# A change to a kernel

A Trainium2 kernel in raw Bass. Each change is traced through the code before it is run; then its result is given, and at the end why.

## The inputs

From the reference program:

~~~python
kernel_name = 'mk_decoder_postln_d1_seqx_r4_3a9f37'
~~~

The reference program's inputs, by name, type and shape:

~~~text
x: float32 [4, 512, 512]
ctx_2048: float32 [4, 512, 512]
L0_attn_Wq: float32 [512, 512]
L0_attn_Wkv_down: float32 [512, 128]
L0_attn_Wk_up: float32 [128, 512]
L0_attn_Wv_up: float32 [128, 512]
L0_xattn_W_qkv: float32 [1536, 512]
L0_xattn_W_o: float32 [512, 512]
L0_xattn_beta_q: float32 []
L0_xattn_beta_k: float32 []
L0_xattn_gate: float32 []
L0_xattn_log_tau: float32 []
L0_ffn_Wg: float32 [8, 512, 512]
L0_ffn_Wu: float32 [8, 512, 512]
L0_ffn_Wd: float32 [8, 512, 512]
L0_ffn_Ga: float32 [2, 512, 64]
L0_ffn_Gb: float32 [2, 64, 512]
L0_ffn_Ua: float32 [2, 512, 64]
L0_ffn_Ub: float32 [2, 64, 512]
L0_ffn_Da: float32 [2, 512, 64]
L0_ffn_Db: float32 [2, 64, 512]
L0_ffn_Wr: float32 [512, 8]
L0_ffn_temperature: float32 [1]
~~~

## The kernel

This version passes the check below. Parts that the changes do not touch are left out, as marked.

~~~python
import math
from contextlib import ExitStack
import numpy as np
import concourse.bass as bass
from concourse import mybir
from concourse.alu_op_type import AluOpType as ALU
ACT = mybir.ActivationFunctionType
AX = mybir.AxisListType.X
F32 = mybir.dt.float32
F16 = mybir.dt.float16
BF16 = mybir.dt.bfloat16
P = 128
B, S, D = 4, 512, 512
H, HD, NOPE = 16, 32, 8
ROPE = HD - NOPE
# ... lines 16 to 19 left out
TT = S // P
DT = D // P
FT = F // P
N = B * S
# ... lines 24 to 27 left out
SW = 64.0
# ... lines 29 to 33 left out
G = 4
TRI = sum((i + 1) * P for i in range(TT))
OFF = {4: 0, 3: 512, 1: 896, 2: 1024}
A_NEXT = ("xT", "c", "row", "rope", "rhi", "rlo", "v", "cat0", "bqn", "maxn", "mTn")
A_KIND = {"mTn": "mT"}
A_PER = {"xT": DT, "c": 1, "row": 2 * TT, "v": TT, "cat0": 2 * TT, "cat1": 2 * TT, "mT": H // G, "pv": H}
A_BANK = {"xT": (6, 7, 6, 7),
          "cat1": (6, 7, 6, 7, 7, 7, 6, 6),
          "row": (6, 7, 7, 7, 6, 7, 6, 7),
# ... lines 43 to 46 left out
          "cat0": (6, 7, 6, 6, 7, 7, 7, 6),
          "mTn": (6,)}
def steps(text):
    return [(k, int(i)) for k, i in (word.split(".") for word in text.split())]
A_PE = steps("""
    xT.0 xT.1 bk.0 bq.5 cat1.0 cat1.1 xT.2 xT.3 bk.1 cat1.2 bq.6 cat1.3 row.0 cat1.4 bk.2 cat1.5 c.0 pv.0 bq.7
    cat1.6 row.1 bk.3 cat1.7 row.2 mT.1 bq.8 pv.1 v.0 row.3 bk.4 bq.9 pv.2 row.4 bq.10 v.1 pv.3 bq.11 bk.5 v.2
    row.5 bq.12 row.6 bk.6 mT.2 pv.4 bq.13 row.7 bk.7 cat0.0 bq.14 cat0.1 pv.5 bk.8 cat0.2 pv.6 cat0.3 bk.9
    cat0.4 bq.15 pv.7 cat0.5 bk.10 pv.8 cat0.6 cat0.7 bk.11 mT.3 pv.9 bqn.0 bk.12 pv.10 bqn.1 bk.13 pv.11 bk.14
    pv.12 bqn.2 bk.15 pv.13 bqn.3 v.3 pv.14 mTn.0 bqn.4 pv.15
""")
A_ACT = steps("""
    xT.0 xT.1 exp.0 xT.2 xT.3 exp.1 hi.0 hi.1 row.0 exp.2 c.0 pv.0 hi.2 row.1 rhi.0 exp.3 row.2 rhi.1 pv.1 hi.3
    row.3 v.0 exp.4 rhi.2 hi.4 pv.2 row.4 rhi.3 v.1 ln.0 pv.3 v.2 row.5 exp.5 rhi.4 hi.5 row.6 rhi.5 exp.6 pv.4
    hi.6 row.7 exp.7 rhi.6 pv.5 hi.7 exp.8 pv.6 hi.8 rhi.7 exp.9 pv.7 hi.9 exp.10 pv.8 hi.10 exp.11 hi.11 pv.9
    exp.12 pv.10 hi.12 exp.13 pv.11 hi.13 exp.14 pv.12 hi.14 exp.15 pv.13 hi.15 v.3 pv.14 pv.15
""")
A_DVE = steps("""
    xT.0 xT.1 cat1.0 cat1.1 max.5 xT.2 xT.3 cat1.2 res.0 cat1.3 lo.0 cat1.4 max.6 cat1.5 res.1 c.0 lo.1 cat1.6
    max.7 cat1.7 res.2 mT.1 rlo.0 lo.2 max.8 lo.3 rlo.1 v.0 max.9 rlo.2 res.3 max.10 v.1 lo.4 rlo.3 max.11 v.2
    ln.0 max.12 rlo.4 mT.2 lo.5 max.13 lo.6 cat0.0 rlo.5 cat0.1 max.14 cat0.2 lo.7 comb.0 cat0.3 cat0.4 max.15
    lo.8 rlo.6 cat0.5 rlo.7 lo.9 cat0.6 cat0.7 lo.10 mT.3 maxn.0 lo.11 comb.1 lo.12 maxn.1 comb.2 lo.13 maxn.2
    lo.14 maxn.3 v.3 lo.15 mTn.0 maxn.4 comb.3
""")
A_POOL = steps("""
    lo.0 rope.0 lo.1 rope.1 lo.2 rope.2 rope.3 lo.3 rope.4 lo.4 rope.5 lo.5 rope.6 lo.6 rope.7 lo.7 lo.8 lo.9
# ... lines 73 to 89 stand in the diff
def own_part(seq, kinds):
    return [u for u in seq if u[0] not in kinds]
A_FIN = [("res", t) for t in range(TT)] + [("ln", 0)]
def _four(kind, *ts):
# ... lines 94 to 172 left out
    def __init__(self, eng, sem, base=0):
        self.eng, self.sem, self.base, self.n = eng, sem, base, 0
    def link(self, ins, wait=None):
# ... lines 176 to 181 left out
    def passed(self, wait=None):
        (wait or self.eng.wait_ge)(self.sem, self.base + self.n)
def decoder(nc, a):
    ctx = ExitStack()
    def sem(name):
        return ctx.enter_context(nc.semaphore(name))
    def sb(stack, name, shape, dt=F32):
        return stack.enter_context(nc.sbuf_tensor(name, shape, dt))
    with ctx:
        banks = ctx.enter_context(nc.psum_tensor("banks", [P, 8, 512], F32))
        max_ps = banks[:, 0:3, :].rearrange("p b n -> p (b n)")
        st_ps = banks[:, 3:6, :].rearrange("p b n -> p (b n)")
        resid = sb(ctx, "resid", [P, NT, D])
        identf = sb(ctx, "identf", [P, P])
        ident16 = sb(ctx, "ident16", [P, P], F16)
# ... lines 197 to 206 left out
        wr16 = sb(ctx, "wr16", [P, DT, 2 * E], F16)
        temp = sb(ctx, "temp", [P, 2])
        sa = ctx.enter_context(ExitStack())
        x_in = sb(sa, "x_in", [P, TT, D])
        xT = sb(sa, "xT", [P, 2, DT, S], F16)
        cT = sb(sa, "cT", [P, 2, S], F16)
        wq = sb(sa, "wq", [P, 2, DT, D], F16)
        wkvd = sb(sa, "wkvd", [P, 2, DT, LAT], F16)
        wku = sb(sa, "wku", [P, 2, D], F16)
        wvu = sb(sa, "wvu", [P, 2, D], F16)
        rows = sb(sa, "rows", [P, 4, H, HD])
        turn_a = sb(sa, "turn_a", [P, H, ROPE // 2, 2])
        turn_b = sb(sa, "turn_b", [P, H, ROPE // 2, 2])
        cossin = sb(sa, "cossin", [P, 2, TT, ROPE // 2, 2])
        cat = sb(sa, "cat", [P, 2 * TT, H, 3, HD], F16)
        vnext = sb(sa, "vnext", [P, H, TT, 66], F16)
        nm16 = sb(sa, "nm16", [P, TT, P], F16)
        own_small = sb(sa, "own_small", [P, H], F16)
        qcT = sb(sa, "qcT", [P, H, S], F16)
# ... lines 226 to 233 stand in the diff
        mask_kq = sb(sa, "mask_kq", [P, P], BF16)
        rsum = sb(sa, "rsum", [P, G, TT])
        x_res = sb(sa, "x_res", [P, TT, D])
        att = sb(sa, "att", [P, TT, D])
        raw_wq = pf[:, :, :].rearrange("p a n -> p (a n)")[:, 0:DT * D].rearrange("p (t n) -> p t n", t=DT)
        raw_osb = osb[:, :, :, :, :].rearrange("p a h t n -> p (a h t n)")
        raw_kvd = raw_osb[:, 0:DT * LAT].rearrange("p (t n) -> p t n", t=DT)
        raw_ku = raw_osb[:, 512:1024]
# ... lines 242 to 247 stand in the diff
        la_raw = qflat[:, 0:3072].bitcast(F32).rearrange("p (n t r) -> p n t r", n=6, t=4)
        laT = qflat[0:R, 3072:5120].rearrange("p (a h n) -> p a h n", a=2, h=2)
        lb_raw = kflat[:, 0:6144].bitcast(F32).rearrange("p (n d) -> p n d", n=6)
        lb16 = kflat[:, 6144:8192].rearrange("p (a h n) -> p a h n", a=2, h=2)
        sa.close()
# ... lines 253 to 255 left out
        cxT = sb(region, "cxT", [P, 2, DT, 512], F16)
        wqw = sb(region, "wqw", [P, 2, 4, D], F16)
        woT = sb(region, "woT", [P, 2, DT, D], F16)
        kq = sb(region, "kq", [P, 2, DT, 512], F16)
        x1row = sb(region, "x1row", [P, TT, D])
        x1T = sb(region, "x1T", [P, 2, 2, DT, P], F16)
        cw = sb(region, "cw", [P, 2, 4, D], F16)
# ... lines 263 to 269 left out
        attT = sb(region, "attT", [P, 2, 2, 4, P], F16)
        raw_q, raw_o = x1row, tsc
        region.close()
        w16 = [sb(ctx, f"w16_{m}", [P, 2, 2, 7, 2, P], F16) for m in range(2)]
        wd16 = sb(ctx, "wd16", [P, 2, 7, 2, 256], F16)
# ... lines 275 to 279 left out
        mid16 = sb(ctx, "mid16", [P, 3, 2, 7, 512], F16)
        msum = sb(ctx, "msum", [P, 4, 512])
        xc = sb(ctx, "xc", [P, PAIRS, 2, 8, 2, 512], F16)
# ... lines 283 to 293 left out
        own_rows = sem("own_rows")
        w_hi = sem("w_hi")
        w_lo = sem("w_lo")
# ... lines 297 to 299 left out
        a_hi = {k: sem(f"a_{k}_hi") for k in ("xT", "c", "v")}
# ... lines 301 to 310 left out
        exp_done = sem("exp_done")
        p_hi = sem("p_hi")
        p_lo_pool = sem("p_lo_pool")
        p_lo_dve = sem("p_lo_dve")
# ... lines 315 to 338 left out
        b_step = sem("b_step")
        b_var = sem("b_var")
        b_ln = sem("b_ln")
        b_rstd = sem("b_rstd")
# ... lines 343 to 355 stand in the diff
        w_scaled = sem("w16_scaled")
        out_step = sem("out_step")
        xs_hi = sem("xs_hi")
        xs_lo = sem("xs_lo")
        xs_step = sem("xs_step")
        slice_loaded = [sem(f"slice{n}_loaded") for n in range(2)]
# ... lines 362 to 382 left out
        def a_bank(u):
            return banks[:, A_BANK[u[0]][u[1]], :]
# ... lines 385 to 388 left out
        def b_bank(u):
            return banks[:, B_BANK[u[0]][u[1]], :]
# ... lines 391 to 418 left out
        def x_blocks(b, half, cols):
            first = 2 * (b % 2)
            return xc[:, b // 2, half, first:first + 2, :, cols].rearrange("p b k n -> p (b k) n")
# ... lines 422 to 438 left out
        def slice_parts(q):
            e, m, f = SLICES[q]
            if m < 2:
                raw = stage[:, q % 2].rearrange("p (b k h n) -> p h b k n", b=2, k=2, h=2)
                sums = wsum[:, :, :].rearrange("p b (k n) -> p b k n", k=2)
                return [(w16[m][:, f, 1, 0:2], w16[m][:, f, 0, 0:2], raw[:, 0]),
                        (w16[m][:, f, 1, 2], w16[m][:, f, 0, 2], raw[:, 1, 1]),
                        (w16[m][:, f, 1, 3:7], w16[m][:, f, 0, 3:7], sums)]
            raw = stage[:, q % 2].rearrange("p (h n) -> p h n", h=2)
            return [(wd16[:, 1, 0:2, f], wd16[:, 0, 0:2, f], raw[:, :, 0:256]),
                    (wd16[:, 1, 2, f], wd16[:, 0, 2, f], raw[:, 1, 256:512]),
                    (wd16[:, 1, 3:7, f], wd16[:, 0, 3:7, f], wsum[:, :, :])]
        K3 = 3 * HD
# ... lines 452 to 455 left out
        def _(sp):
# ... lines 457 to 459 left out
            sp.dma_start(raw_wq, a["Wq"].rearrange("(t p) n -> p t n", p=P)).then_inc(w_loaded[0], 16)
            sp.dma_start(raw_kvd, a["Wkv"].rearrange("(t p) n -> p t n", p=P)).then_inc(w_loaded[1], 16)
            sp.dma_start(raw_ku, a["Wku"]).then_inc(w_loaded[2], 16)
            sp.dma_start(raw_vu, a["Wvu"]).then_inc(w_loaded[3], 16)
# ... lines 464 to 471 stand in the diff
            sp.dma_start(wr_raw[:, :, :], a["Wr"].rearrange("(t p) e -> p t e", p=P)).then_inc(s_loaded, 16)
            for n, name in enumerate(("gate", "beta_q", "beta_k", "log_tau")):
                sp.dma_start(coef[:, n:n + 1], a[name].partition_broadcast(P)).then_inc(s_loaded, 16)
            sp.dma_start(temp[:, 0:1], a["temperature"].partition_broadcast(P)).then_inc(s_loaded, 16)
            def move_values(b, half):
                heads = slice(half * 8, half * 8 + 8)
                sp.wait_ge(a_ready["pv"], a_upto(b - 1, ("pv", half * 8 + 7)))
                sp.dma_start(vcat[:, heads], vnext[:, heads]).then_inc(v_moved[half], 16)
# ... lines 480 to 486 stand in the diff
            sp.wait_ge(cat_stored, 16)
# ... lines 488 to 494 stand in the diff
            load_x(x_res, 0, res_loaded)
            with sp.Fori(1, B - 1) as b:
                sp.wait_ge(a_ready["xT"], a_upto(b, ("xT", DT - 1)))
# ... lines 498 to 511 left out
            for half in range(2):
                sp.wait_ge(v_moved[half], B * 16 + FREE)
# ... lines 514 to 518 left out
            sp.wait_ge(st_ready, B * H + FREE)
# ... lines 520 to 554 left out
        def _(pool):
# ... lines 556 to 575 left out
                               pattern=[[1, P]], channel_multiplier=-1).then_inc(consts, 1)
            own_row = own_small[K3:K3 + G, :].rearrange("p (g j) -> p g j", j=G)
            pool.wait_ge(consts, 14)
            pool.memset(own_small[K3:K3 + G, :], 0.0).then_inc(own_rows, 1)
# ... lines 580 to 585 stand in the diff
                    if k == "rope":
                        n, t = nxt * (2 * TT) + i, i // 2
                        pool.wait_ge(a_drained["row"], a_upto(nxt, ("row", i)))
                        pool.wait_ge(roped, n * 4 + FREE)
                        pair = rows[:, i % 4, :, NOPE:HD].rearrange("p h (i two) -> p h i two", two=2)
                        for j, dst in ((0, turn_a), (1, turn_b)):
                            cs = cossin[:, j, t].unsqueeze(1).to_broadcast([P, H, ROPE // 2, 2])
                            nc.gpsimd.tensor_tensor(dst[:, :, :, :], pair, cs, ALU.mult).then_inc(roped, 1)
                        pool.wait_ge(roped, n * 4 + (2 + FREE))
                        half = NOPE + ROPE // 2
                        nc.gpsimd.tensor_tensor(rows[:, i % 4, :, NOPE:half], turn_a[:, :, :, 0], turn_a[:, :, :, 1],
                                                ALU.subtract).then_inc(roped, 1)
                        nc.gpsimd.tensor_tensor(rows[:, i % 4, :, half:HD], turn_b[:, :, :, 1], turn_b[:, :, :, 0],
                                                ALU.add).then_inc(roped, 1)
                    elif k == "lo":
                        pool.wait_ge(p_hi, b * H + (i + 1))
                        nc.gpsimd.tensor_tensor(plo[:, i % 2, 0:POOL_COLS], pf[:, i % 2, 0:POOL_COLS],
                                                phi[:, i % 2, 0:POOL_COLS], ALU.subtract).then_inc(p_lo_pool, 1)
# ... lines 604 to 614 left out
            def differences(p, k):
# ... lines 616 to 619 left out
                for j, blk in enumerate((0, 2, 3, 1)):
                    nc.gpsimd.tensor_tensor(xsum[:, j], xc[:, p, 0, blk, k], xc[:, p, 1, blk, k], ALU.add).then_inc(xs_step, 1)
# ... lines 622 to 634 left out
            def slice_blocks(q):
                m = SLICES[q][1]
                if m < 2:
                    raw = stage[:, q % 2].rearrange("p (t h n) -> p t h n", t=4, h=2)
                    a11, a12, a21, a22 = raw[:, 0:2, 0], raw[:, 2:4, 0], raw[:, 0:2, 1], raw[:, 2:4, 1]
                    sums = [wsum[:, j].rearrange("p (k n) -> p k n", k=2) for j in range(4)]
                else:
                    raw = stage[:, q % 2].rearrange("p (h n) -> p h n", h=2)
                    a11, a12, a21, a22 = raw[:, 0, 0:256], raw[:, 0, 256:512], raw[:, 1, 0:256], raw[:, 1, 256:512]
                    sums = [wsum[:, j] for j in range(4)]
                return a11, a12, a21, a22, sums
            def slice_sums(q):
# ... lines 647 to 653 left out
                if SLICES[q][1] < 2:
                    nc.gpsimd.tensor_tensor(s1, a21, a22, ALU.add).then_inc(ws_step, 1)
# ... lines 656 to 667 left out
            def early_lows(q):
                for k, (lo, hi, raw) in enumerate(slice_parts(q)):
                    pool.wait_ge(w_hi2, 3 * q + k + 1)
                    nc.gpsimd.tensor_tensor(lo, raw, hi, ALU.subtract).then_inc(w_early, 1)
# ... lines 672 to 695 left out
        def _(pe):
# ... lines 697 to 705 left out
            def heads(seq, b, nxt, earlier, first=0, end=None):
                for n, (k, i) in enumerate(seq[:end]):
# ... lines 708 to 723 left out
                    elif k == "c":
                        pe.wait_ge(w_lo, 2)
                        pe.wait_ge(a_drained["xT"], a_upto(own, ("xT", DT - 1)))
                        three(bank, lambda x, j: wkvd[:, x, j, :], lambda y, j: xT[:, y, j, :], DT, done)
                    elif k == "row":
                        ts = slice(i // 2 * P, (i // 2 + 1) * P)
                        if i == 0:
                            pe.wait_ge(w_lo, 1)
# ... lines 732 to 734 left out
                        else:
                            if i == 1:
                                pe.wait_ge(w_lo, 4)
# ... lines 738 to 743 left out
                    elif k in ("cat0", "cat1"):
                        pe.wait_ge(cat_lo, own * (2 * TT) + (i + 1 + FREE))
                        out = bank.bitcast(F16)
                        for j in range(8):
                            src = cat[:, i, (k == "cat1") * 8 + j].rearrange("p a n -> p (a n)")
                            mm = nc.tensor.transpose(out[0:K3, j * P:(j + 1) * P], src, ident16[:, :])
                        mm.then_inc(done, 1)
                    elif k in ("bq", "bqn"):
                        pe.wait_ge(max_done, (own * H + i) * 4 + FREE)
                        if k == "bqn" and i == 0:
                            pe.wait_ge(a_drained["cat0"], a_upto(own, ("cat0", 2 * TT - 1)))
                        if k == "bq" and i == 8:
                            pe.wait_ge(a_drained["cat1"], a_upto(own, ("cat1", 2 * TT - 1)))
                        for t in range(TT):
                            w = (t + 1) * P
                            o = OFF[t + 1]
                            nc.tensor.matmul(max_ps[:, o:o + w], qcT[0:K3, i, t * P:(t + 1) * P], kcT[0:K3, i, 0:w],
# ... lines 761 to 764 left out
                    elif k in ("mT", "mTn"):
                        pe.wait_ge(nm_ready, own * (H // G) + (i + 1 + FREE))
                        out = bank.bitcast(F16)
# ... lines 768 to 770 left out
                    elif k == "bk":
                        if i == 0:
                            pe.wait_ge(own_rows, 3)
                        if i % G == 0:
                            pe.wait_ge(a_drained["mT"], a_upto(own, ("mT", i // G)))
                        pe.wait_ge(exp_done, own * H + (i + FREE))
                        for t in range(TT):
                            w = S - t * P
                            o = OFF[TT - t]
                            nc.tensor.matmul(st_ps[:, o:o + w], kcT[0:K3 + G, i, t * P:(t + 1) * P],
                                             qcT[0:K3 + G, i, t * P:S], start=True, stop=False)
                            mm = nc.tensor.matmul(st_ps[:, o:o + P], identb[:, :], mask_kq[:, :], start=False, stop=True)
                        mm.then_inc(st_ready, 1)
                    elif k == "pv":
                        pe.wait_ge(p_lo_pool, own * H + (i + 1 + FREE))
                        pe.wait_ge(p_lo_dve, own * H + (i + 1 + FREE))
                        if i % 8 == 0:
                            pe.wait_ge(v_moved[i // 8], own * 16 + (16 + FREE))
                        for q in range(TT):
                            out = bank[:, q * 65:(q + 1) * 65]
                            for t in range(q + 1):
                                o = OFF[TT - t] + (q - t) * P
                                for x, w in enumerate((phi, plo)):
                                    mm = nc.tensor.matmul(out, w[:, i % 2, o:o + P], vcat[:, i, t, 0:65],
# ... lines 795 to 801 stand in the diff
                    mm = nc.tensor.transpose(banks[0:R, 4 + n % 2, t * P:(t + 1) * P], la_raw[:, n, t, :], identf[:, :])
                mm.then_inc(la_turned, 1)
            def low_rank(n):
                pe.wait_ge(lora_lo, 2 * (n + 1))
# ... lines 806 to 812 stand in the diff
                    turn_factor(u[1])
                elif u[0] == "fold":
                    low_rank(u[1])
                else:
# ... lines 817 to 823 stand in the diff
            pe.wait_ge(a_drained["mT"], a_upto(0, ("mT", 0)))
            with pe.Fori(0, B - 1) as b:
                heads(A_PE, b, b + 1, A_PE)
            heads(own_part(A_PE, A_NEXT), B - 1, B, A_PE)
            pe.wait_ge(max_done, B * H * 4 + FREE)
            pe.wait_ge(exp_done, B * H + FREE)
# ... lines 830 to 906 left out
            def product(out, l, r, k, start, stop):
# ... lines 908 to 945 left out
        def _(act):
            def scaled(out, in_, scale):
                return nc.scalar.activation(out, in_, ACT.Copy, scale=scale)
            act.wait_ge(consts, 14)
            def heads(seq, b, nxt):
                for k, i in seq:
# ... lines 952 to 954 left out
                    if k in ("xT", "c", "row", "v", "pv"):
                        act.wait_ge(a_ready[k], a_upto(own, u))
                    if k == "xT":
                        if i == 0:
                            act.wait_ge(a_ready["row"], a_upto(own - 1, ("row", 2 * TT - 2)))
                        scaled(xT[:, 0, i, :], a_bank(u), SX).then_inc(a_hi[k], 1)
                    elif k == "c":
                        act.wait_ge(a_ready["v"], a_upto(own - 1, ("v", TT - 1)))
                        scaled(cT[:, 0, :], a_bank(u), 1.0 / SW).then_inc(a_hi[k], 1)
                    elif k == "row":
                        act.wait_ge(cat_lo, own * (2 * TT) + (i - 3 + FREE))
                        scaled(rows[:, i % 4], a_bank(u).rearrange("p (h n) -> p h n", h=H), SQ / (SX * SW))\
                            .then_inc(a_drained[k], 1)
                    elif k == "v":
# ... lines 969 to 971 left out
                        scaled(vnext[:, :, i, 0:HD], a_bank(u).rearrange("p (h n) -> p h n", h=H), SV / (SX * SW))\
                            .then_inc(a_hi[k], 1)
                    elif k == "rhi":
# ... lines 975 to 977 left out
                        scaled(dst, rows[:, i % 4].unsqueeze(2).to_broadcast([P, H, 2, HD]), 1.0).then_inc(cat_hi, 1)
                    elif k == "exp":
                        g = own * H + i
# ... lines 981 to 983 left out
                        nc.scalar.activation(pf[:, i % 2, :], st_ps[:, 0:TRI], ACT.Exp,
                                             scale=1.0 / (SQ * SQ * math.sqrt(HD))).then_inc(exp_done, 1)
                    elif k == "hi":
                        g = own * H + i
                        act.wait_ge(exp_done, g + (1 + FREE))
                        act.wait_ge(a_ready["pv"], g + (FREE - 1))
                        scaled(phi[:, i % 2, :], pf[:, i % 2, :], 1.0).then_inc(p_hi, 1)
                    elif k == "pv":
                        if i % G == 0:
                            act.wait_ge(comb_done, own * (H // G) + (i // G - 1 + FREE))
                        scaled(osb[:, i // G % 2, i % G], a_bank(u)[:, 0:TT * 65].rearrange("p (t n) -> p t n", t=TT), 1.0)\
# ... lines 995 to 998 left out
                        act.wait_ge(ln_done, was + 1)
                        nc.scalar.activation(rstd[:, 0:TT], lnv[:, 0:TT], ACT.Exp, scale=-0.5).then_inc(rstd_ready, 1)
            heads(next_part(A_ACT, A_NEXT)[:DT], None, 0)
            for n, (w, raw) in enumerate(((wq, raw_wq), (wkvd, raw_kvd), (wku, raw_ku), (wvu, raw_vu))):
# ... lines 1003 to 1023 stand in the diff
            last = own_part(A_ACT, A_NEXT)
            at = last.index(("hi", 13))
            heads(last[:at], B - 1, None)
            act.wait_ge(bq_loaded, 16)
            scaled(wqw[:, 0], raw_q[:, :, :], SW).then_inc(bw_hi, 1)
# ... lines 1029 to 1032 left out
            scaled(wr16[:, :, 0:E], wr_raw[:, :, :], SW).then_inc(wr_step, 1)
            def slice_scaled(q):
                act.wait_ge(slice_loaded[q % 2], 32 * (q // 2 + 1))
                scaled(stage[:, q % 2], stage[:, q % 2], SW).then_inc(w_scaled, 1)
            def slice_high(q):
                scale = SW
# ... lines 1039 to 1043 left out
                for k, (lo, hi, raw) in enumerate(slice_parts(q)):
                    if k == 2:
                        act.wait_ge(ws_step, 4 * (q + 1))
                    scaled(hi, raw, scale).then_inc(w_hi2, 1)
            def differences_high(p, k):
                act.wait_ge(xs_step, (2 * p + k + 1) * 8)
                scaled(xc[:, p, 0, 4:8, k], xsum[:, :, :], 1.0).then_inc(xs_hi, 1)
            def cross(seq, b, nxt):
                for k, t in seq:
                    u = (k, t)
                    own = nxt if k in B_NEXT else b
                    if k in COPIED:
                        dst, scale = {"cT": (cxT[:, 0, t, :], SX), "A": (kq[:, 0, t, :], 1.0 / SW), "CW": (cw[:, 0, t, :], 1.0 / SW)}[k]
# ... lines 1057 to 1061 left out
                        scaled(copy, b_bank(u), scale).then_inc(b_drained[k], 1)
# ... lines 1063 to 1070 left out
                        scaled(dst, copy, 1.0).then_inc(b_hi[k], 1)
                    elif k in ("xT", "aT", "x2", "wo"):
# ... lines 1073 to 1083 left out
                        scaled(dst, src, scale).then_inc(b_hi[k], 1)
# ... lines 1085 to 1118 left out
            scaled(rt[:, 0:2].rearrange("p a t e -> p t a e"), banks[:, 0, 0:NT * 16].rearrange("p (t a e) -> p t a e", t=NT, a=2),
                   1.0 / (SX * SW)).then_inc(r_act, 1)
# ... lines 1121 to 1133 left out
            def copy(r, name, x):
# ... lines 1135 to 1142 left out
                scaled(dst, banks[:, c_bank(part, x), :], 1.0).then_inc(c_copied, 1)
            def silu(out, in_):
                return nc.scalar.activation(out, in_, ACT.Silu, scale=1.0 / (SX * SW))
            def mid_high(v, name):
                act.wait_ge(mid_step, 8 * v + {"m11": 1, "m22": 2, "S3": 4, "S1": 5, "S2": 6, "m21": 7, "S4": 8}[name])
                scaled(mid16[:, v % 3, 0, MID_BLK[name]], mid_value(name), 1.0).then_inc(mid_hi, 1)
            late = None
            for r, (kind, n, f) in enumerate(C_ROUNDS):
# ... lines 1151 to 1173 left out
                silu(sil[:, :], banks[:, c_bank("D", 0), :]).then_inc(sil_ready, 1)
# ... lines 1175 to 1191 left out
                silu(sil[:, :], banks[:, c_bank("C", 0), :]).then_inc(sil_ready, 1)
# ... lines 1193 to 1196 left out
        def _(dve):
            ts_, tt_, stt = nc.vector.tensor_scalar, nc.vector.tensor_tensor, nc.vector.scalar_tensor_tensor
# ... lines 1199 to 1210 left out
            def heads(seq, b, nxt):
                for k, i in seq:
# ... lines 1213 to 1228 left out
                    elif k in ("cat0", "cat1"):
                        half = int(k == "cat1")
                        dve.wait_ge(a_ready[k], a_upto(own, u))
                        if i == 0:
                            dve.wait_ge(st_ready, (own - 1) * H + (8 * half + 8 + FREE))
# ... lines 1234 to 1236 left out
                    elif k in ("max", "maxn"):
                        g = own * H + i
                        if i % G == 0:
                            dve.wait_ge(nm_ready, own * (H // G) + (i // G + FREE))
# ... lines 1241 to 1245 left out
                        if i % G == G - 1:
                            dve.wait_ge(max_done, g * 4 + (4 + FREE))
                            dve.wait_ge(a_ready["mT"], own * (H // G) + (i // G + FREE))
                            ts_(nm16[:, :, K3:K3 + G], nmf[:, :, :], 1.0 / SNM, None, ALU.mult).then_inc(nm_ready, 1)
                    elif k in ("mT", "mTn"):
                        dve.wait_ge(a_ready["mT"], a_upto(own, u))
                        dve.wait_ge(st_ready, (own - 1) * H + (i * G + G + FREE))
                        src = a_bank(u).bitcast(F16)[K3:K3 + G, 0:S]
                        nc.vector.tensor_copy(qcT[K3:K3 + G, i * G:(i + 1) * G, :], src.unsqueeze(1).to_broadcast([G, G, S]))\
                            .then_inc(a_drained["mT"], 1)
                    elif k == "lo":
                        dve.wait_ge(p_hi, own * H + (i + 1))
                        tt_(plo[:, i % 2, POOL_COLS:TRI], pf[:, i % 2, POOL_COLS:TRI], phi[:, i % 2, POOL_COLS:TRI],
                            ALU.subtract).then_inc(p_lo_dve, 1)
                    elif k == "comb":
                        chain = Chain(dve, comb_step, own * (2 * H // G) + 2 * i)
                        dve.wait_ge(comb_done, own * (H // G) + (i + FREE))
                        dve.wait_ge(a_drained["pv"], a_upto(own, ("pv", i * G + G - 1)))
                        src = osb[:, i % 2]
                        o4 = att[:, :, i * P:(i + 1) * P].rearrange("p t (h n) -> p h t n", h=G)
                        chain.link(nc.vector.reciprocal(rsum[:, :, :], src[:, :, :, 64]))
                        chain.link(tt_(o4, src[:, :, :, 0:HD], src[:, :, :, HD:2 * HD], ALU.add))
                        tt_(o4, o4, rsum[:, :, :].unsqueeze(3).to_broadcast([P, G, TT, HD]), ALU.mult).then_inc(comb_done, 1)
                    elif k == "res":
                        was = b - 1
                        chain = Chain(dve, norm_step, was * A_NORM + i)
                        dve.wait_ge(comb_done, b * (H // G) + FREE)
                        dve.wait_ge(res_loaded, was * 16 + 16)
                        row = resid[:, was * TT + i, :]
                        stt(out=row, in0=att[:, i, :], scalar=1.0 / SV, in1=x_res[:, i, :], op0=ALU.mult, op1=ALU.add)\
                            .then_inc(res_read, 1)
                        wait_apart(res_read, was * TT + (i + 1 + FREE))
                        chain.link(nc.vector.bn_stats(stats[:, i, :], row), wait_apart)
                        nc.vector.bn_aggr(mv[:, i, :], stats[:, i, :]).then_inc(var_ready, 1)
                    elif k == "ln":
# ... lines 1281 to 1284 left out
                        for t in range(TT):
                            row = resid[:, was * TT + t, :]
                            ts_(row, row, mv[:, t, 0:1], rstd[:, t:t + 1], ALU.subtract, ALU.mult).then_inc(x1_written, 1)
                        assert chain.n == A_NORM - TT, chain.n
            heads(next_part(A_DVE, A_NEXT)[:DT], None, 0)
            for n, (w, raw) in enumerate(((wq, raw_wq), (wkvd, raw_kvd), (wku, raw_ku), (wvu, raw_vu))):
                dve.wait_ge(w_hi, n + 1)
                if len(raw.shape) == 3:
                    low(w[:, 1].rearrange("p t n -> p (t n)"), raw.rearrange("p t n -> p (t n)"),
                        w[:, 0].rearrange("p t n -> p (t n)"), SW).then_inc(w_lo, 1)
                else:
                    low(w[:, 1], raw, w[:, 0], SW).then_inc(w_lo, 1)
            def factor_lows(n):
                dve.wait_ge(lora_hi, 2 * n + 1)
                low(lb16[:, n % 2, 1, :], lb_raw[:, n], lb16[:, n % 2, 0, :], SW).then_inc(lora_lo, 1)
                dve.wait_ge(lora_hi, 2 * n + 2)
                low(laT[:, n % 2, 1, :], banks[0:R, 4 + n % 2, :], laT[:, n % 2, 0, :], SW).then_inc(lora_lo, 1)
            def turn_row(i):
# ... lines 1303 to 1305 left out
                dve.wait_ge(a_drained["row"], a_upto(0, ("row", i)))
                dve.wait_ge(roped, i * 4 + FREE)
                pair = rows[:, i % 4, :, NOPE:HD].rearrange("p h (i two) -> p h i two", two=2)
                for j, dst in ((0, turn_a), (1, turn_b)):
                    cs = cossin[:, j, t].unsqueeze(1).to_broadcast([P, H, ROPE // 2, 2])
                    tt_(dst[:, :, :, :], pair, cs, ALU.mult).then_inc(roped, 1)
                dve.wait_ge(roped, i * 4 + (2 + FREE))
# ... lines 1313 to 1331 stand in the diff
            dve.wait_ge(fold_stored, 5 * 16)
            heads(own_part(A_DVE, ("res", "ln")), 0, 1)
            with dve.Fori(1, B - 1) as b:
                heads(A_DVE, b, b + 1)
# ... lines 1336 to 1339 left out
            low(wqw[:, 1].rearrange("p t n -> p (t n)"), raw_q[:, :, :].rearrange("p t n -> p (t n)"),
                wqw[:, 0].rearrange("p t n -> p (t n)"), SW).then_inc(bw_lo, 1)
# ... lines 1342 to 1345 left out
            chain.link(ts_(coef[:, 4:5], coef[:, 4:5], 1.0, None, ALU.add))
            chain.link(nc.vector.reciprocal(coef[:, 4:5], coef[:, 4:5]))
            chain.link(ts_(coef[:, 6:7], coef[:, 4:5], -1.0, 1.0, ALU.mult, ALU.add))
            chain.link(tt_(coef[:, 6:7], coef[:, 6:7], coef[:, 2:3], ALU.mult))
            chain.link(stt(out=coef[:, 6:7], in0=coef[:, 4:5], scalar=coef[:, 1:2], in1=coef[:, 6:7], op0=ALU.mult, op1=ALU.add))
            chain.link(ts_(coef[:, 6:7], coef[:, 6:7], D ** -0.5, 1.0 / (SX * SX), ALU.mult, ALU.mult))
            chain.link(tt_(coef[:, 7:8], coef[:, 6:7], coef[:, 5:6], ALU.mult))
            assert chain.n == COEF_STEPS
            dve.wait_ge(wr_step, 1)
            low(wr16[:, :, E:2 * E], wr_raw[:, :, :], wr16[:, :, 0:E], SW).then_inc(wr_step, 1)
            def top_k(t0, b):
# ... lines 1357 to 1364 left out
                for j in range(2):
                    steps_of[j].passed()
                    ts_(small[:, t0 + j, 0:1], top8[:, j, 0, 0:1], -1.0, None, ALU.mult).then_inc(neg_ready, 1)
# ... lines 1368 to 1376 left out
                for j in range(2):
# ... lines 1378 to 1381 left out
                    stt(out=attf[:, t, :], in0=tsc[:, t, :], scalar=kth, in1=ex[:, t % 2, :], op0=ALU.is_ge,
                        op1=ALU.mult, accum_out=small[:, t, 2:3]).then_inc(att_ready, 1)
            def cross(seq, b, nxt):
                chain = None if b is None else Chain(dve, b_step, b * B_STEPS)
                for k, t in seq:
# ... lines 1387 to 1398 left out
                    elif k == "norm":
# ... lines 1400 to 1406 left out
                        row = x2row[:, t, :]
                        stt(out=row, in0=b_bank(("out", t)), scalar=sm[:, 3:4], in1=resid[:, b * TT + t, :], op0=ALU.mult,
                            op1=ALU.add).then_inc(b_drained["out"], 1)
                        wait_apart(b_drained["out"], upto(b, ("out", t)))
                        chain.link(nc.vector.bn_stats(stats[:, t, :], row), wait_apart)
                        nc.vector.bn_aggr(mv[:, t, :], stats[:, t, :]).then_inc(b_var, 1)
                    elif k == "ln":
                        dve.wait_ge(b_rstd, b + 1)
                        refine(chain, 0, TT)
                        for i in range(TT):
                            row = x2row[:, i, :]
                            ts_(row, row, mv[:, i, 0:1], rstd[:, i:i + 1], ALU.subtract, ALU.mult).then_inc(x2_written, 1)
# ... lines 1419 to 1428 left out
            tt_(dve_tmp, rt[:, 0], rt[:, 1], ALU.add).then_inc(wr_step, 1)
# ... lines 1430 to 1483 left out
            def final_norm(p):
                dve.wait_ge(f_rstd, p + 1)
                refine(final, 0, 2 * TT)
                for t in range(2 * TT):
                    row = resid[:, p * 2 * TT + t, :]
                    ts_(row, row, mv[:, t, 0:1], rstd[:, t:t + 1], ALU.subtract, ALU.mult).then_inc(y_ready, 1)
            def slice_low(q):
                for k, (lo, hi, raw) in enumerate(slice_parts(q)):
                    dve.wait_ge(w_hi2, 3 * q + k + 1)
                    low(lo, raw, hi, SW).then_inc(w_late, 1)
            def add_saved(r, x, saved, name):
# ... lines 1495 to 1499 left out
                tt_(saved, banks[:, k, :], saved, ALU.add).then_inc(c_sum, 1)
            def hidden(r, v):
# ... lines 1502 to 1514 left out
                stt(out=m11[:, :], in0=banks[:, d1, :], scalar=up, in1=sil[:, :], op0=ALU.mult, op1=ALU.mult).then_inc(mid_step, 1)
# ... lines 1516 to 1521 left out
                stt(out=s5[1], in0=s5[1], scalar=up, in1=s5[0], op0=ALU.mult, op1=ALU.mult).then_inc(mid_step, 1)
                sums_done(4)
                dve.wait_ge(sil_ready, 4 * v + 3)
                stt(out=s2[1], in0=s2[1], scalar=up, in1=s2[0], op0=ALU.mult, op1=ALU.mult).then_inc(mid_step, 1)
# ... lines 1526 to 1529 left out
                tt_(mid_value("S1"), s2[1], s5[1], ALU.add).then_inc(mid_step, 1)
# ... lines 1531 to 1536 left out
                stt(out=m21[:, :], in0=banks[:, c1, :], scalar=up, in1=sil[:, :], op0=ALU.mult, op1=ALU.mult).then_inc(mid_step, 1)
# ... lines 1538 to 1540 left out
            def add(r, n):
                e, p = n // 2, n % 2
                def weighed(i, j, x, value):
                    for t in range(2):
                        row = (2 * p + i) * TT + 2 * x + t
# ... lines 1546 to 1619 left out
~~~

## The check

Each version is built for the chip and then run in the instruction-level simulator with its race detector on. The run must end, and the outputs must be finite and agree with the reference within bounds. A version can fail by a data race, a semaphore race, a deadlock, NaN or inf, wrong values, a read of memory that it has not written, or a refusal by the build. The simulator fills memory that was never written with NaN and refuses most reads of bytes that still belong to an earlier tile.

## Change 1, to the kernel above

~~~diff
--- before.py
+++ after.py
@@ -73,17 +73,16 @@
     lo.10 lo.11 lo.12 lo.13 lo.14 lo.15
 """)
 A_START_PE = steps("""
-    xT.0 xT.1 xT.2 xT.3 turn.0 turn.1 row.0 c.0 row.1 fold.0 row.2 v.0 row.3 turn.2 fold.1 row.4 v.1 turn.3 fold.2 v.2
-    row.5 turn.4 fold.3 row.6 turn.5 fold.4 row.7 fold.5
+    xT.0 xT.1 xT.2 xT.3 turn.0 turn.1 row.0 c.0 fold.0 row.1 row.2 turn.2 v.0 row.3 fold.1 turn.3 row.4 v.1 fold.2 turn.4 row.5
+    v.2 row.6 fold.3 turn.5 row.7 fold.4 fold.5
 """)
 A_START_ACT = steps("""
-    fold.0 fold.1 row.0 c.0 row.1 rhi.0 row.2 rhi.1 row.3 v.0 fold.2 rhi.2 row.4 rhi.3 v.1 fold.3 v.2 row.5 rhi.4 fold.4
-    row.6 rhi.5 fold.5 row.7 rhi.6 rhi.7 v.3
+    half.0 half.1 row.0 c.0 row.1 rhi.0 fold.0 row.2 rhi.1 half.2 row.3 v.0 fold.1 rhi.2 row.4 half.3 rhi.3 v.1 fold.2 row.5 v.2
+    half.4 rhi.4 fold.3 row.6 half.5 rhi.5 row.7 rhi.6 fold.4 rhi.7 fold.5 v.3
 """)
 A_START_DVE = steps("""
-    half.0 half.1 rope.0 c.0 rope.1 rlo.0 fold.0 v.0 rope.2 rlo.1 half.2 rope.3 rlo.2 fold.1 v.1 rope.4 rlo.3 half.3 fold.2
-    v.2 rope.5 rlo.4 half.4 fold.3 rope.6 rlo.5 half.5 fold.4 rope.7 fold.5 cat0.0 rlo.6 cat0.1 cat0.2 cat0.3 rlo.7 cat0.4
-    cat0.5 cat0.6 cat0.7 maxn.0 maxn.1 maxn.2 maxn.3 v.3 mTn.0 maxn.4
+    half.0 half.1 rope.0 c.0 rope.1 rlo.0 half.2 v.0 rope.2 rlo.1 rope.3 rlo.2 half.3 v.1 rope.4 rlo.3 half.4
+    v.2 rope.5 rlo.4 rope.6 rlo.5 half.5 rope.7 cat0.0 rlo.6 cat0.1 cat0.2 cat0.3 rlo.7 cat0.4 cat0.5 cat0.6 cat0.7 maxn.0 maxn.1 maxn.2 maxn.3 v.3 mTn.0 maxn.4
 """)
 def next_part(seq, kinds):
     return [u for u in seq if u[0] in kinds]
@@ -226,8 +225,8 @@
         kcT = sb(sa, "kcT", [P, H, S], F16)
         vcat = sb(sa, "vcat", [P, H, TT, 66], F16)
         pf = sb(sa, "pf", [P, 2, TRI])
-        phi = sb(sa, "phi", [P, 2, TRI], F16)
-        plo = sb(sa, "plo", [P, 2, TRI], F16)
+        low_high = sb(sa, "low_high", [P, 4, TRI], F16)
+        phi, plo = low_high[:, 0:2], low_high[:, 2:4]
         osb = sb(sa, "osb", [P, 2, G, TT, 65])
         nmf = sb(sa, "nmf", [P, TT, G])
         mask_qk = sb(sa, "mask_qk", [P, P], BF16)
@@ -242,6 +241,7 @@
         raw_vu = raw_osb[:, 1024:1536]
         w_top = sb(sa, "w_top", [P, 3, 4, 512])
         w_cat = vcat[:, :, :, :].rearrange("p h t n -> p (h t n)").bitcast(F32)[:, 0:2048].rearrange("p (t n) -> p t n", t=4)
+        product = [raw.rearrange("p a n -> p (a n)")[:, 0:2048].rearrange("p (t n) -> p t n", t=4) for raw in (pf[:, :, :], low_high[:, :, :].bitcast(F32))]
         w_raw = [w_cat, w_top[:, 0], w_top[:, 1], w_top[:, 2], x_res[:, :, :], att[:, :, :]]
         qflat = qcT[:, :, :].rearrange("p h s -> p (h s)")
         kflat = kcT[0:R, :, :].rearrange("p h s -> p (h s)")
@@ -343,13 +343,13 @@
         x2_written = sem("x2_written")
         x1_fetched = sem("x1_fetched")
         x2_kept = sem("x2_kept")
-        la_loaded = [sem(f"la{n}_loaded") for n in range(6)]
-        lb_loaded = [sem(f"lb{n}_loaded") for n in range(6)]
+        factors_loaded = [sem(f"factors{n}_loaded") for n in range(6)]
         wf_loaded = [sem(f"wf{n}_loaded") for n in range(6)]
         la_turned = sem("la_turned")
         lora_hi = sem("lora_hi")
         lora_lo = sem("lora_lo")
         lora_mm = sem("lora_mm")
+        lora_out = sem("lora_out")
         lora_added = sem("lora_added")
         cat_stored = sem("cat_stored")
         fold_stored = sem("fold_stored")
@@ -464,8 +464,8 @@
             sp.dma_start(cossin[:, :, :, :, :], a["cossin"]).then_inc(cossin_loaded, 16)
             for n in range(6):
                 la, lb = (a[name][n // 3] for name in LORA[n % 3])
-                sp.dma_start(la_raw[:, n], la.rearrange("(t p) r -> p t r", p=P)).then_inc(la_loaded[n], 16)
-                sp.dma_start(lb_raw[:, n], lb).then_inc(lb_loaded[n], 16)
+                sp.dma_start(la_raw[:, n], la.rearrange("(t p) r -> p t r", p=P)).then_inc(factors_loaded[n], 16)
+                sp.dma_start(lb_raw[:, n], lb).then_inc(factors_loaded[n], 16)
                 if n % 2:
                     for k in (n - 1, n):
                         sp.dma_start(w_raw[k], a[WN[k % 3]][k // 3].rearrange("(t p) n -> p t n", p=P)).then_inc(wf_loaded[k], 16)
@@ -480,7 +480,7 @@
             sp.wait_ge(a_ready["xT"], a_upto(0, ("xT", DT - 1)))
             load_x(x_in, 1, x_loaded)
             def store_fold(n):
-                sp.wait_ge(lora_added, 4 * (n + 1))
+                sp.wait_ge(lora_added, n + 1)
                 sp.dma_start(w_fold[n // 3, n % 3].rearrange("(t p) n -> p t n", p=P), w_raw[n])\
                     .then_inc(fold_stored if n else cat_stored, 16)
             store_fold(0)
@@ -488,7 +488,7 @@
             sp.wait_ge(a_drained["v"], a_upto(0, ("v", TT - 1)))
             move_values(0, 0)
             move_values(0, 1)
-            for n in (5, 4, 1, 2, 3):
+            for n in range(1, 6):
                 store_fold(n)
             sp.wait_ge(fold_stored, 5 * 16)
             sp.wait_ge(res_read, FREE)
@@ -580,6 +580,13 @@
             pool.wait_ge(own_rows, 1)
             pool.affine_select(out=own_row, in_=own_row, compare_op=ALU.not_equal, fill=SNM, base=0,
                                pattern=[[0, H // G], [-1, G]], channel_multiplier=1).then_inc(own_rows, 1)
+            pool.wait_ge(own_rows, 2)
+            nc.gpsimd.tensor_copy(kcT[K3:K3 + G, :, :], own_small[K3:K3 + G, :].unsqueeze(2).to_broadcast([G, H, S])).then_inc(own_rows, 1)
+            pool.wait_ge(own_rows, 3)
+            for n in range(6):
+                pool.wait_ge(wf_loaded[n], 16)
+                pool.wait_ge(lora_out, 4 * (n + 1))
+                nc.gpsimd.tensor_tensor(w_raw[n], w_raw[n], product[n % 2], ALU.add).then_inc(lora_added, 1)
             pool.wait_ge(cossin_loaded, 16)
             def heads(seq, b, nxt):
                 for k, i in seq:
@@ -795,7 +802,7 @@
                                                           start=(t == 0 and x == 0), stop=(t == q and x == 1))
                         mm.then_inc(done, 1)
             def turn_factor(n):
-                pe.wait_ge(la_loaded[n], 16)
+                pe.wait_ge(factors_loaded[n], 32)
                 if n >= 2:
                     pe.wait_ge(lora_lo, 2 * (n - 1))
                 for t in range(4):
@@ -806,7 +813,7 @@
                 for t in range(4):
                     ts = slice(t * P, (t + 1) * P)
                     if n:
-                        pe.wait_ge(lora_added, 4 * (n - 1) + t + 1)
+                        pe.wait_ge(lora_out, 4 * (n - 1) + t + 1)
                     three(banks[:, t, :], lambda x, i: laT[:, n % 2, x, ts], lambda y, i: lb16[:, n % 2, y, :], 1, lora_mm)
             for u in A_START_PE:
                 if u[0] == "turn":
@@ -817,7 +824,7 @@
                     at = next_part(A_PE, A_NEXT).index(u)
                     heads(next_part(A_PE, A_NEXT), None, 0, [], at, at + 1)
             at = next_part(A_PE, A_NEXT).index(("cat0", 0))
-            pe.wait_ge(lora_added, 24)
+            pe.wait_ge(lora_out, 24)
             heads(next_part(A_PE, A_NEXT), None, 0, [], at)
             for k in ("xT", "c", "row", "v", "cat0"):
                 pe.wait_ge(a_drained[k], a_upto(0, (k, A_PER[k] - 1)))
@@ -1003,21 +1010,28 @@
                 act.wait_ge(w_loaded[n], 16)
                 scaled(w[:, 0], raw, SW).then_inc(w_hi, 1)
             def factor_halves(n):
-                act.wait_ge(lb_loaded[n], 16)
+                act.wait_ge(factors_loaded[n], 32)
                 if n >= 2:
                     act.wait_ge(lora_mm, 4 * (n - 1))
                 scaled(lb16[:, n % 2, 0, :], lb_raw[:, n], SW).then_inc(lora_hi, 1)
                 act.wait_ge(la_turned, n + 1)
                 scaled(laT[:, n % 2, 0, :], banks[0:R, 4 + n % 2, :], SW).then_inc(lora_hi, 1)
-            act.wait_ge(own_rows, 2)
-            scaled(kcT[K3:K3 + G, :, :], own_small[K3:K3 + G, :].unsqueeze(2).to_broadcast([G, H, S]), 1.0).then_inc(own_rows, 1)
+            def move_product(n):
+                if n == 0:
+                    act.wait_ge(w_lo, 4)
+                elif n >= 2:
+                    act.wait_ge(lora_added, n - 1)
+                for t in range(4):
+                    act.wait_ge(lora_mm, 4 * n + t + 1)
+                    scaled(product[n % 2][:, t], banks[:, t, :], 1.0 / (SW * SW)).then_inc(lora_out, 1)
             for u in A_START_ACT:
                 if u[0] == "fold":
-                    if u[1] == 2:
-                        act.wait_ge(w_lo, 4)
+                    move_product(u[1])
+                elif u[0] == "half":
                     factor_halves(u[1])
                 else:
                     heads([u], None, 0)
+            act.wait_ge(lora_added, 6)
             heads(own_part(A_ACT, ("res", "ln")), 0, 1)
             with act.Fori(1, B - 1) as b:
                 heads(A_ACT, b, b + 1)
@@ -1313,19 +1327,11 @@
                 half = NOPE + ROPE // 2
                 tt_(rows[:, i % 4, :, NOPE:half], turn_a[:, :, :, 0], turn_a[:, :, :, 1], ALU.subtract).then_inc(roped, 1)
                 tt_(rows[:, i % 4, :, half:HD], turn_b[:, :, :, 1], turn_b[:, :, :, 0], ALU.add).then_inc(roped, 1)
-            def add_product(n):
-                dve.wait_ge(wf_loaded[n], 16)
-                for t in range(4):
-                    dve.wait_ge(lora_mm, 4 * n + t + 1)
-                    stt(out=w_raw[n][:, t], in0=banks[:, t, :], scalar=1.0 / (SW * SW), in1=w_raw[n][:, t],
-                        op0=ALU.mult, op1=ALU.add).then_inc(lora_added, 1)
             for u in A_START_DVE:
                 if u[0] == "rope":
                     turn_row(u[1])
                 elif u[0] == "half":
                     factor_lows(u[1])
-                elif u[0] == "fold":
-                    add_product(u[1])
                 else:
                     heads([u], None, 0)
             dve.wait_ge(cat_stored, 16)
~~~

### Trace

1. Hunks, in order.
- Start lists: PE, ACT and DVE orders change. ACT now has `half.n` (factor split) and `fold.n` (product move); DVE loses `fold`.
- `phi`, `plo` become views of one `low_high` [P,4,TRI] F16.
- `product`: two F32 views [P,4,512], over `pf` and over `low_high`.
- Semaphores: 12 `la/lb_loaded` become 6 `factors_loaded`; `lora_out` is new.
- SP: both factor loads share a semaphore; `store_fold` waits n+1; stores go 1..5.
- Pool: the copy into `kcT[96:100]`, then six adds `w_raw[n] += product[n%2]`.
- PE: waits renamed to `factors_loaded` 32 and `lora_out`.
- ACT: loses the `kcT` copy, gains `move_product` and a wait for `lora_added` 6.
- DVE: `add_product` is removed.

2. Shapes and space. TRI = 128+256+384+512 = 1280. `pf` flat is 2560 F32. `low_high` as F32 is [P,4,640], also 2560. Both hold 0:2048. `low_high` takes 4·1280·2 = 10240 bytes, the sum of the old two. `phi[:, i % 2, ...]` on a view indexes as before, `plo` starting at slot 2. The PE block's `def product(out, l, r, ...)` is local to that function, so Pool and ACT still see the list. Names and space close.

3. Operand legality. Pool's add reads SBUF only (`w_raw`, `product`), all [P,4,512] F32: `w_cat`, the `w_top` slices, `x_res` and `att` match. Pool's copy is SBUF to SBUF at partitions 96..99 on F16. The Trainium skill's PSUM page says GpSimd cannot touch PSUM; ACT does the PSUM read here with `scaled(product[n % 2][:, t], banks[:, t, :], ...)`. Legal.

4. Does a shared load semaphore pass early? Each `factors_loaded[n]` gets 16+16, and both PE and ACT wait 32, the full total. The Trainium skill's DMA page warns about partial counts shared by two transfers; no wait here uses one. Closed.

5. Own rows. Memset gives 1, affine_select 2, the Pool copy 3, with Pool waits at 1, 2 and 3. PE's `bk` i=0 waits 3, still the total. Does the copy hit factor bytes? `la_raw` holds 3072 F16 = 6·4·64, so R = 64; `lb_raw` and `lb16` lie in `kcT[0:64]`, disjoint from 96..99. Closed.

6. `product[0]` overlays `raw_wq`. ACT and DVE read that while making `w_hi` and `w_lo`. ACT's n=0 move waits `w_lo` 4, after both. n=1 writes `low_high`, not yet used. For n=2, `lora_added` 1 means add 0 has read `product[0]`; for n=5, `lora_added` 4 means add 3 has read `product[1]`. Add n waits `wf_loaded[n]` and `lora_out` 4(n+1), so four moves are complete. Closed at first, middle and last trip.

7. After the fold, `exp` writes `pf`, `hi` writes `phi`, and Pool and DVE write `plo`. ACT waits `lora_added` 6 before batch 0's heads; both `lo` writers wait `p_hi`, which follows. The Pool reads of `product` are behind them all. Closed.

8. PSUM banks 0..3. PE writes fold n bank t after `lora_out` 4(n-1)+t+1, the ACT drain of the same bank. `bqn` and later use follows `lora_out` 24. Banks 4 and 5: turn n waits `lora_lo` 2(n-1), DVE's last read of half n-2; fold 5 waits `lora_lo` 12. Closed.

9. `laT`/`lb16` reuse: ACT half n waits `lora_mm` 4(n-1), fold n-2 done. DVE's low parts wait `lora_hi`, which comes after that. With DVE's fold gone, what holds `cat0.0` from overwriting `qcT` while fold 4 reads it? DVE waits `a_ready["cat0"]`; PE issues `cat0.0` only after `lora_out` 24, which needs all 24 `lora_mm`. Ordered.

10. Stores. `store_fold(n)` waits n+1, the Pool's in-order count of whole adds. `cat_stored` still precedes `move_values` into `vcat`; `fold_stored` 80 precedes the `x_res` load and DVE's `att` writes. Closed.

11. Deadlock walk. PE turns 0 and 1 feed ACT halves 0 and 1, DVE makes `lora_lo` 4. PE row.0, c.0, fold.0, row.1; ACT row.0, c.0, row.1, rhi.0, fold.0. PE turn.2 feeds ACT half.2 (`lora_mm` 4 met). DVE half.2 then v.0. ACT takes row.3 before v.0 while PE issues v.0 before row.3; that pair stood in the old lists too, so row.3's bank cannot need v.0's drain, or the passing version would have hung.
ACT fold.1 frees banks for PE fold.2. Half.3 needs turn.3 and fold.1, both earlier on PE. Row.4 needs `rlo.0`, row.5 `rlo.1`, row.6 `rlo.2`, row.7 `rlo.3`; each stands earlier on DVE with its `rhi` earlier on ACT. ACT fold.2 needs add 0, whose Pool instructions wait only on loads and ACT's own fold.0.

12. Later part. Half.4 needs fold.2 and turn.4; DVE half.4 then v.2; PE row.6 may wait for v.2's drain, which needs nothing later on PE. Fold.3 on PE needs `lora_lo` 8, half.3. Half.5 needs fold.3 and turn.5; both stand before row.7. Fold.4 needs half.4, fold.5 needs half.5, and ACT's half.5 precedes fold.4. ACT v.3 follows fold.5, while PE v.3 follows `lora_out` 24. No cycle in these.

13. One order differs: PE now issues row.5 before v.2, and ACT likewise, while `next_part(A_PE, A_NEXT)` has v.2 before row.5. `heads(..., at, at + 1)` is called on that sequence, so any bank wait worked out from it could make row.5 wait for v.2. Row.5 is bank 7. The bank of v.2 and the waits at 708 to 723 are left out. If v.2 is bank 6, row.5's bank-7 predecessor is earlier work and row.6 (bank 6) follows v.2 in both orders. If it is bank 7, a hang is possible. Printed lines do not settle it; the swap made alike on PE and ACT fits different banks.

14. Other effects of that swap: `a_ready` and `a_drained` count per kind, and within rows and within v the order is kept. DVE's v.2 then rope.5 meets both, since ACT does row.5 and v.2 back to back.

15. Weighing: every printed buffer hand-over closes. The riskiest new access is ACT's product move into `pf` and `low_high`, closed by `act.wait_ge(lora_added, n - 1)` and the final wait of 6. The leftover risk is a hang from row.5 against v.2. A pass is forecast, with deadlock as the alternative.

Verdict before the run: it passes the check (chance of passing: 68 in 100).

### Result

The version passed the check. It also gave the right result on a Trainium2 chip.

## Why change 1 passed

A near version failed with a data race:

~~~text
RaceCondition: Single-core race (core 0)
WRITE(pf) without proper synchronization with prior op READ(pf) which is Pool instruction #27, but this WRITE is only synchronized with Pool instructions through #26.
Prior Instruction I-434 :  PL TensorTensor wait:S[lora_out]>=20 out=[dt.float32@x_res_set:[[2048, 128], [1, 2048]]] in=[dt.float32@x_res_set:[[2048, 128], [1, 2048]], dt.float32@pf_set:[[2560, 128], [1, 2048]]] op=AluOpType.add  update:S[lora_added]++1
[cut]
~~~

From that version to this one:

~~~diff
--- before.py
+++ after.py
@@ -344,6 +344,5 @@
         x1_fetched = sem("x1_fetched")
         x2_kept = sem("x2_kept")
-        la_loaded = [sem(f"la{n}_loaded") for n in range(6)]
-        lb_loaded = [sem(f"lb{n}_loaded") for n in range(6)]
+        factors_loaded = [sem(f"factors{n}_loaded") for n in range(6)]
         wf_loaded = [sem(f"wf{n}_loaded") for n in range(6)]
         la_turned = sem("la_turned")
@@ -466,6 +465,6 @@
             for n in range(6):
                 la, lb = (a[name][n // 3] for name in LORA[n % 3])
-                sp.dma_start(la_raw[:, n], la.rearrange("(t p) r -> p t r", p=P)).then_inc(la_loaded[n], 16)
-                sp.dma_start(lb_raw[:, n], lb).then_inc(lb_loaded[n], 16)
+                sp.dma_start(la_raw[:, n], la.rearrange("(t p) r -> p t r", p=P)).then_inc(factors_loaded[n], 16)
+                sp.dma_start(lb_raw[:, n], lb).then_inc(factors_loaded[n], 16)
                 if n % 2:
                     for k in (n - 1, n):
@@ -804,5 +803,5 @@
                         mm.then_inc(done, 1)
             def turn_factor(n):
-                pe.wait_ge(la_loaded[n], 16)
+                pe.wait_ge(factors_loaded[n], 32)
                 if n >= 2:
                     pe.wait_ge(lora_lo, 2 * (n - 1))
@@ -1012,5 +1011,5 @@
                 scaled(w[:, 0], raw, SW).then_inc(w_hi, 1)
             def factor_halves(n):
-                act.wait_ge(lb_loaded[n], 16)
+                act.wait_ge(factors_loaded[n], 32)
                 if n >= 2:
                     act.wait_ge(lora_mm, 4 * (n - 1))
@@ -1033,4 +1032,5 @@
                 else:
                     heads([u], None, 0)
+            act.wait_ge(lora_added, 6)
             heads(own_part(A_ACT, ("res", "ln")), 0, 1)
             with act.Fori(1, B - 1) as b:
~~~

The riskiest new access is `product[0]`, a view of `pf`. ACT fills it, Pool's `tensor_tensor` reads it, and batch 0's `exp` then overwrites it. Before the change, DVE added the product straight from PSUM and `pf` was not involved.

The line that keeps this right is `act.wait_ge(lora_added, 6)`, placed before `heads(own_part(A_ACT, ("res", "ln")), 0, 1)`. The near version lacks it. Its message names a Pool add with `S[lora_out]>=20` on `x_res` and `pf`. Since 4·(4+1) = 20, that is add 4, reading `product[0]`.

The later `pf` write is synchronized only through Pool #26, likely add 3. That fits ACT's last earlier wait, in `move_product(5)`: `lora_added` ≥ 4, so adds 0 to 3. The writer is likely `exp.0`, which the message does not name.

No other wait covers it: PE goes on at `lora_out` 24, which counts ACT's moves and not Pool's adds, and `fold_stored` holds DVE and SP, not ACT. With 6 awaited, add 5's read of `low_high` is also finished before `hi` writes `phi`. The rule, from the message and the code, is that a write on one engine must wait, directly or through other engines, for another engine's last read of the same bytes.

The trace in hindsight. The forecast was right. Step 7 decided it: ACT waits `lora_added` 6 before batch 0's heads. Step 15 names that wait too, and the near version's race shows what its absence costs.

Step 5 is false in "`la_raw` holds 3072 F16 = 6·4·64": 6·4·64 is 1536, the number of F32 elements after the bitcast. R = 64 still follows.

Step 13 left open a hang from row.5 ahead of v.2, because v.2's bank and the PE waits are left out. The simulator run settles that it does not hang there, and the chip run gave the right result. Step 12's "may wait for v.2's drain" also rested on unprinted lines; step 11's view of row.3's bank did not, since it follows from the printed old lists and the pass of the version before.

To carry over. When a scratch view over a later working buffer is handed to another engine, check that the next writer of that buffer waits for the reader's last count; the reuse waits inside the alternating loop leave the final reads uncovered.
